# A change to a kernel

A Trainium2 kernel in raw Bass. Each change is traced through the code before it is run; then its result is given, and at the end why.

## The inputs

From the reference program:

~~~python
kernel_name = 'mk_dlrm_tower_d1_rec_r8_98f66c'
~~~

The reference program's inputs, by name, type and shape:

~~~text
r_dense_t: float32 [512, 256]
ids: int32 [512, 26]
tbl_0: float32 [1000, 64]
tbl_1: float32 [1250, 64]
tbl_2: float32 [1000, 64]
tbl_3: float32 [1250, 64]
tbl_4: float32 [125000, 64]
tbl_5: float32 [1250, 64]
tbl_6: float32 [1250, 64]
tbl_7: float32 [125000, 64]
tbl_8: float32 [125000, 64]
tbl_9: float32 [1250, 64]
tbl_10: float32 [1000, 64]
tbl_11: float32 [12500, 64]
tbl_12: float32 [1000, 64]
tbl_13: float32 [1250, 64]
tbl_14: float32 [1000, 64]
tbl_15: float32 [1250, 64]
tbl_16: float32 [1250, 64]
tbl_17: float32 [12500, 64]
tbl_18: float32 [1250, 64]
tbl_19: float32 [1250, 64]
tbl_20: float32 [1250, 64]
tbl_21: float32 [1000, 64]
tbl_22: float32 [1250, 64]
tbl_23: float32 [1000, 64]
tbl_24: float32 [1250, 64]
tbl_25: float32 [1000, 64]
W_top1: float32 [768, 512]
b_top1: float32 [512]
W_top2: float32 [512, 256]
b_top2: float32 [256]
W_top3: float32 [256, 1]
L0_rec_Wd: float32 [128, 256]
L0_rec_gd: float32 [128]
L0_rec_bd: float32 [128]
L0_rec_Ws: float32 [128, 64]
L0_rec_gs: float32 [128]
L0_rec_bs: float32 [128]
L0_rec_Wsi: float32 [32, 26]
L0_rec_gsi: float32 [32]
L0_rec_bsi: float32 [32]
L0_rec_Wl: float32 [512, 528]
L0_rec_gl: float32 [512]
L0_rec_bl: float32 [512]
~~~

## The kernel

This version passes the check below. Parts that the changes do not touch are left out, as marked.

~~~python
from contextlib import ExitStack
import numpy as np
import concourse.bass as bass
from concourse import mybir
B = 512
NF = 26
D = 64
E = 128
P = 32
MAXD, USED = 512, 384
DD = 256
H1, H2 = 512, 256
EPS = 1e-5
BT = 128
ROUNDS = B // BT
TILES = BT * NF // 128
STARTS = [0, 4, 8, 10, 14, 18, 20, 24, TILES]
GROUPS = len(STARTS) - 1
GT = 4
BANK_B = 16
BANKS = BT // BANK_B
PATTERN = 13
HALF = 64
BLK = 4
CHUNKS = 5
QUARTERS = 4
ZB = BT // QUARTERS
ZS = BANK_B // QUARTERS
Z_COPIES = ((0, 3), (3, 6), (6, BANKS))
Z_LAST = {stop - 1: n for n, (start, stop) in enumerate(Z_COPIES)}
SUMS = P + 2
TOPK = (USED + DD) // 128
MIX = 1
PAIR = 4
STEPS = ROUNDS * GROUPS
LAST = ROUNDS - 1
SQUARES = [(jb, ib) for jb in range(P // 8) for ib in range(jb, P // 8)]
Z_AT = [SQUARES.index((jb, jb)) - jb for jb in range(P // 8)]
Z_ORDER = 3, 2, "sums", 1, 0
Z_PARTS = len(Z_ORDER)
Z_READY = 5, 5, 4, 4, 3
TURN_Z = {GROUPS + 3: Z_ORDER[:3], GROUPS + 4: Z_ORDER[3:]}
TURN_PAIRS = GROUPS + 5
TURNS = (4,), (0, 1, 2, 3)
LATE_TURNS = (4,), (2, 3), (0, 1)
LAYER1, LAYER2 = GROUPS + 5, GROUPS + 6
LAYERS = (4, 2), (3, 0, 1)
FIRST, FINAL = LATE_TURNS[0][0], LATE_TURNS[-1][-1]
STATS = GROUPS + 6
TURN_L = GROUPS + 8
TOP1 = {GROUPS + 9: (0, 1), GROUPS + 10: (2, 3)}
RELU1 = GROUPS + 10
TOP2 = GROUPS + 11
EARLY_OUT = BT * (LAST - 1)
OUT_STEP = STEPS - 4
POOL_SCALES = STEPS - 4, STEPS - 3, STEPS - 2
WARM = ()
QUIET = ()
def group_tiles(q):
    return list(range(STARTS[q], STARTS[q + 1]))
def bank_parts(m):
    n = BANK_B // 2
    mm, base = m % (BANKS // 2), PATTERN * (m // (BANKS // 2))
    parts = []
    for tt in range(n * NF * mm // HALF, (n * NF * (mm + 1) - 1) // HALF + 1):
        first, last = HALF * tt // NF, (HALF * tt + HALF - 1) // NF
        lo, hi = max(first, n * mm), min(last, n * mm + n - 1)
        parts.append((base + tt, tt, P * (lo - n * mm), P * (hi + 1 - n * mm), lo - first, hi + 1 - first))
    return parts
def last_bank(q):
    return max(m for m in range(BANKS) if any(p[0] in group_tiles(q) for p in bank_parts(m)))
assert all(bank_parts(m)[-1][0] in group_tiles(m) for m in range(BANKS))
VEC = {}
# ... lines 74 to 77 left out
NVEC = sum(n for _, n in VEC.values())
def dlrm_tower(nc, tbl, ids, base, ident, vecs, bs_row, ws_t, wsi_rows, places, slots, dense_t, wd_t, wl_chunks, picks, w1, w2, out):
    fp32, i32 = mybir.dt.float32, mybir.dt.int32
    ALU, ACT, AX = mybir.AluOpType, mybir.ActivationFunctionType, mybir.AxisListType
    ctx = ExitStack()
    with ctx:
        def sb(name, shape, dt=fp32):
            return ctx.enter_context(nc.sbuf_tensor(name, shape, dt))
        def ps(name, shape):
            return ctx.enter_context(nc.psum_tensor(name, shape, fp32))
        def sem(name):
            return ctx.enter_context(nc.semaphore(name))
        idx = sb("idx", [128, ROUNDS * TILES], i32)
        idx_base = sb("idx_base", [128, ROUNDS * TILES], i32)
        identity = sb("identity", [128, 128])
# ... lines 93 to 102 left out
        dense = sb("dense", [128, DD // 128, B])
        wd = sb("wd", [128, DD // 128, E])
# ... lines 105 to 113 left out
        def col(name, k=0, n=1):
            at = VEC[name][0] + k
            return vec[:, at:at + n]
        xn = sb("xn", [128, ROUNDS, E])
        x_stats = sb("x_stats", [128, ROUNDS, 6])
        x_mean_var = sb("x_mean_var", [128, ROUNDS, 2])
        x_std = sb("x_std", [128, ROUNDS])
        x_rstd = sb("x_rstd", [128, ROUNDS])
        x_t = sb("x_t", [128, B])
        emb = sb("emb", [128, TILES, D])
        emb_t = sb("emb_t", [128, 2, GT // 2, 128])
        u_sq = sb("u_sq", [128, 2, GT, E])
        u_var = sb("u_var", [128, 2, GT])
        u_std = sb("u_std", [128, 2, GT])
        u_rstd = sb("u_rstd", [128, 2, GT])
        u_norm = sb("u_norm", [128, TILES, E])
        y = sb("y", [128, 2, BANK_B, P])
        y_sq = sb("y_sq", [128, 2, BANK_B, P])
        y_var = sb("y_var", [128, 2, BANK_B])
        y_std = sb("y_std", [128, 2, BANK_B])
        y_rstd = sb("y_rstd", [128, 2, BANK_B])
        x_sum = sb("x_sum", [128, ROUNDS, 2])
        rows = sb("rows", [128, BT, P + 2])
        z_raw = sb("z_raw", [128, ZB, P + 1])
        z = sb("z", [128, CHUNKS * 128])
        z_t = sb("z_t", [128, CHUNKS, BT])
        stats = sb("stats", [128, 6])
        mean_var = sb("mean_var", [128, 2])
        carrier = sb("carrier", [128, 1])
        l_std = sb("l_std", [128, 1])
# ... lines 144 to 148 left out
        h2 = sb("h2", [128, H2 // 128, B])
        y_out = sb("y_out", [1, B])
        ps_u = ps("ps_u", [128, 2, 2, GT, E])
        ps_y = ps("ps_y", [128, 2, 512])
        ps_z = ps("ps_z", [128, 512])
        ps_p = ps("ps_p", [128, 512])
        ids_in, base_in, ident_in, vec_in, bs_in = (sem(n) for n in ("ids_in", "base_in", "ident_in", "vec_in", "bs_in"))
        ws_in, wsi_in, dense_in, wd_in = (sem(n) for n in ("ws_in", "wsi_in", "dense_in", "wd_in"))
        wl_in, pick_in, w1_in, w2_in = (sem(n) for n in ("wl_in", "pick_in", "w1_in", "w2_in"))
# ... lines 158 to 165 left out
        x_mm, x_stat, x_aggr, x_root, x_inv, x_norm, x_tr, x_ready = (
            sem(n) for n in ("x_mm", "x_stat", "x_aggr", "x_root", "x_inv", "x_norm", "x_tr", "x_ready"))
        emb_turned, emb_copied = sem("emb_turned"), sem("emb_copied")
        u_mm, u_squared, u_root, u_inv, u_scaled = (
            sem(n) for n in ("u_mm", "u_squared", "u_root", "u_inv", "u_scaled"))
        y_mm, y_shifted, y_squared, y_summed, y_root, y_inv, y_scaled = (
            sem(n) for n in ("y_mm", "y_shifted", "y_squared", "y_summed", "y_root", "y_inv", "y_scaled"))
# ... lines 173 to 176 left out
        h1_mm, h1_ready, h2_mm, h2_ready, out_mm, out_copied, stored = (
            sem(n) for n in ("h1_mm", "h1_ready", "h2_mm", "h2_ready", "out_mm", "out_copied", "stored"))
        rows_scaled = sem("rows_scaled")
# ... lines 180 to 182 left out
        h2_part = [sem(f"h2_part{c}") for c in range(H2 // 128)]
        def wait(eng, s, n):
            if n > 0:
                eng.wait_ge(s, n)
        def live(g):
            return 0 <= g < STEPS
        def round_at(s, lag):
            r = (s - lag) // GROUPS
            return r if (s - lag) % GROUPS == 0 and 0 <= r < LAST else None
        def due(s, lag):
            return round_at(s, lag) is not None
        def due_of(s, table):
            return [(round_at(s, lag), what) for lag, what in table.items() if due(s, lag)]
        def z_copy_of(m):
            return next(n for n, (start, stop) in enumerate(Z_COPIES) if start <= m < stop)
        def z_cols(slot):
            at = (P + 1) * (slot - ZS * Z_COPIES[z_copy_of(slot // ZS)][0])
            return slice(at, at + P + 1)
        def z_rows(jb):
            whole = z[:, :]
            return bass.AP(whole.tensor, whole.offset + 64 * Z_AT[jb], [list(whole.ap[0]), [8, 8], [64, P // 8], [1, 8]])
        def z_of_sums():
            whole = z[:, :]
            at = 64 * SQUARES.index((2, 2)) + 32
            return bass.AP(whole.tensor, whole.offset + at, [list(whole.ap[0]), [128, 2], [8, 4], [1, 4]])
        U00, U01, U10, U11 = (ps_u[:, g, k, :, :].rearrange("p k e -> p (k e)") for g in range(2) for k in range(2))
        Y0, Y1 = ps_y[:, 0, :], ps_y[:, 1, :]
        H1_BANKS = U10[:, 0:BT], U11[:, 0:BT], Y0[:, 0:BT], U01[:, 0:BT]
        Z_TURN_BANKS = Y1, ps_z[:, :], Y1
        L_TURN_BANKS = Y1[:, 0:BT], ps_z[:, 0:BT], ps_p[:, 0:BT]
        H2_BANKS = ps_z[:, 0:BT], Y1[:, 0:BT]
        def spare_bank(g):
            return ps_u[:, g % 2, 1, :, :].rearrange("p k e -> p (k e)")
        LAYER_K, DENSE_K = tuple(range(USED // 128)), tuple(range(USED // 128, TOPK))
        block = ctx.enter_context(nc.Block())
        @block.sync
        def _(sp):
            sp.dma_start(idx[:, :], ids).then_inc(ids_in, 16)
            sp.dma_start(idx_base[:, :], base).then_inc(base_in, 16)
            sp.dma_start(ws_raw[:, :], ws_t).then_inc(ws_in, 16)
            sp.dma_start(wsi_raw[:, :, :], wsi_rows).then_inc(wsi_in, 16)
            sp.dma_start(place[:, :, :], places).then_inc(wsi_in, 16)
            sp.dma_start(identity[:, :], ident).then_inc(ident_in, 16)
            sp.dma_start(wd[:, :, :], wd_t).then_inc(wd_in, 16)
            sp.dma_start(dense[:, :, :], dense_t).then_inc(dense_in, 16)
            sp.dma_start(vec[:, :], vecs).then_inc(vec_in, 16)
            sp.dma_start(bs_rep[:, :], bs_row).then_inc(bs_in, 16)
            sp.wait_ge(gathered[0], 16 * len(group_tiles(0)))
            sp.dma_start(pick[:, :, :, :], picks).then_inc(pick_in, 16)
            sp.dma_start(slot[:, :, :], slots).then_inc(slot_in, 16)
            sp.wait_ge(gathered[2], 16 * len(group_tiles(2)))
            sp.dma_start(wl[:, :, :], wl_chunks).then_inc(wl_in, 16)
            sp.wait_ge(gathered[4], 16 * len(group_tiles(4)))
            sp.dma_start(w_top1[:, :, :], w1).then_inc(w1_in, 16)
            sp.wait_ge(gathered[6], 16 * len(group_tiles(6)))
            sp.dma_start(w_top2[:, :, :], w2).then_inc(w2_in, 16)
            sp.wait_ge(out_copied, 3)
            sp.dma_start(out, y_out[:, :]).then_inc(stored, 16)
            sp.wait_ge(stored, 16)
        @block.gpsimd
        def _(pool):
            pool.wait_ge(idx_ready, 1)
            for t in range(ROUNDS):
                for q in range(GROUPS):
                    wait(pool, emb_turned, GROUPS * (t - 1) + q + 1)
                    for k in group_tiles(q):
                        g = TILES * t + k
                        pool.indirect_dma_start(
                            emb[:, k, :], None, tbl, bass.IndirectOffsetOnAxis(ap=idx[:, g:g + 1], axis=0),
                        ).then_inc(gathered[q], 16)
            for g in POOL_SCALES:
                b0 = BANK_B * (g % BANKS)
                pool.wait_ge(y_inv, g + 1)
                pool.wait_ge(z_mm, g + 1 - BANKS)
                nc.gpsimd.tensor_tensor(rows[:, b0:b0 + BANK_B, 2:P + 2], y[:, g % 2, :, :],
                                        y_rstd[:, g % 2, :].unsqueeze(2).broadcast_to([128, BANK_B, P]),
                                        ALU.mult).then_inc(rows_scaled, 1)
        @block.tensor
        def _(pe):
            def project_dense(rounds):
                pe.wait_ge(dense_in, 16)
                pe.wait_ge(wd_in, 16)
                for r in rounds:
                    for k in range(DD // 128):
                        mm = nc.tensor.matmul(ps_p[:, E * r:E * (r + 1)], dense[:, k, BT * r:BT * (r + 1)], wd[:, k, :],
                                              start=(k == 0), stop=(k == DD // 128 - 1))
                if rounds[-1] == LAST:
                    mm.then_inc(x_mm, 1)
            def turn_dense():
                pe.wait_ge(x_norm, 1)
                for r in range(ROUNDS):
                    mm = nc.tensor.transpose(ps_p[:, BT * r:BT * (r + 1)], xn[:, r, :], identity[:, :])
                mm.then_inc(x_tr, 1)
            def bias_row():
                pe.wait_ge(bs_in, 16)
                pe.wait_ge(wsi_step, 3)
                nc.tensor.matmul(ps_z[:, 0:P], bs_rep[:, :], wsi[0:NF, 0, 0, :], start=True, stop=True).then_inc(shift_mm, 1)
            def sum_dense():
                pe.wait_ge(x_ready, 1)
                pe.wait_ge(filled, 2)
                for r in range(ROUNDS):
                    mm = nc.tensor.matmul(ps_p[:, r:r + 1], x_t[:, BT * r:BT * (r + 1)], rows[:, 0, 0:1],
                                          start=True, stop=True)
                mm.then_inc(sx_mm, 1)
            def weights_of_sums(chunks):
                if chunks[0] == 0:
                    pe.wait_ge(sx_ready, 1)
                    pe.wait_ge(wl_in, 16)
                    pe.wait_ge(mix_step, 3 * CHUNKS)
                for c in chunks:
                    nc.tensor.matmul(ps_p[0:SUMS, :], sum_mix[:, c, :], wl[:, c, :], start=(c == 0),
                                     stop=(c == CHUNKS - 1)).then_inc(sum_mm, 1)
            def place_sums(c):
                pe.wait_ge(wl_sum_ready, 1)
                pe.wait_ge(slot_in, 16)
                if c == CHUNKS - 1:
                    pe.wait_ge(wl_scaled, CHUNKS - 1)
                nc.tensor.matmul(ps_p[:, :], slot[:, c - (CHUNKS - 2), :], wl_sum[:, :], start=True,
                                 stop=True).then_inc(placed_mm, 1)
            def turn_gathers(g):
                r, q = divmod(g, GROUPS)
                pe.wait_ge(gathered[q], 16 * len(group_tiles(q)) * (r + 1))
                wait(pe, u_scaled, g - 1)
                wait(pe, emb_copied, g)
                for i, k in enumerate(group_tiles(q)[::2]):
                    mm = nc.tensor.transpose(ps_u[:, g % 2, 0, 2 + i, :],
                                             emb[:, k:k + 2, :].rearrange("p k d -> p (k d)"), identity[:, :])
                mm.then_inc(emb_turned, 1)
            def project(g):
                pe.wait_ge(emb_copied, g + 1)
                if due(g, TURN_PAIRS):
                    pe.wait_ge(zt_copied, len(TURNS) * round_at(g, TURN_PAIRS) + 1)
                for i in range(len(group_tiles(g % GROUPS)) // 2):
                    for half in range(2):
                        rows_of = slice(D * half, D * (half + 1))
                        mm = nc.tensor.matmul(ps_u[:, g % 2, half, i, :], emb_t[rows_of, g % 2, i, :], ws_c[rows_of, :],
                                              start=True, stop=True)
                mm.then_inc(u_mm, 1)
            def mix_features(g):
                pe.wait_ge(u_scaled, g + 1)
                wait(pe, y_shifted, g)
                parts = bank_parts(g % BANKS)
                for n, (tile, tt, lo, hi, b0, b1) in enumerate(parts):
                    for w in range(2):
                        rows_of = slice(HALF * w, HALF * (w + 1))
                        mm = nc.tensor.matmul(ps_y[:, w, lo:hi], u_norm[rows_of, tile, :], wsi[rows_of, tt, b0:b1, :],
                                              start=(n == 0), stop=(n == len(parts) - 1), skip_group_check=True)
                mm.then_inc(y_mm, 1)
            def pairs(g):
                r, m = divmod(g, BANKS)
                if g in POOL_SCALES:
                    pe.wait_ge(rows_scaled, g - POOL_SCALES[0] + 1)
                else:
                    pe.wait_ge(y_scaled, min(g, POOL_SCALES[0]) + 1)
                if m == 0:
                    pe.wait_ge(x_placed, r + 1)
                if m in (start for start, _ in Z_COPIES):
                    wait(pe, z_copied, len(Z_COPIES) * r + z_copy_of(m))
                for b in range(BANK_B * m, BANK_B * (m + 1)):
                    quarter, bb = b % QUARTERS, b // QUARTERS
# ... lines 343 to 345 left out
            def turn_pairs(r, chunks, bank):
                pe.wait_ge(z_ready, Z_PARTS * r + max(Z_READY[c] for c in chunks))
                for i, c in enumerate(chunks):
                    mm = nc.tensor.transpose(bank[:, BT * i:BT * (i + 1)], z[:, 128 * c:128 * (c + 1)], identity[:, :])
                mm.then_inc(z_turned, 1)
            def interaction_layer(r, chunks, bank):
                for c in chunks:
                    if c == FIRST:
                        pe.wait_ge(wl_scaled, CHUNKS)
                    mm = nc.tensor.matmul(bank, z_t[:, c, :], wl[:, c, :], start=(c == FIRST), stop=(c == FINAL))
                if chunks[-1] == FINAL:
                    mm.then_inc(l_mm, 1)
            def turn_layer(r, bank):
                pe.wait_ge(l_scaled, r + 1)
                for c in range(USED // 128):
                    mm = nc.tensor.transpose(bank[:, BT * c:BT * (c + 1)], l_norm[:, 128 * c:128 * (c + 1)], identity[:, :])
                mm.then_inc(l_turned, 1)
            def late_turn_layer():
                for c in range(USED // 128):
                    pe.wait_ge(l_scaled, LAST + c + 1)
                    nc.tensor.transpose(L_TURN_BANKS[c], l_norm[:, 128 * c:128 * (c + 1)], identity[:, :]).then_inc(l_turned, 1)
            def top1(r, chunks):
                if chunks[0] == 0:
# ... lines 369 to 378 left out
            def top2(r):
                pe.wait_ge(w2_in, 16)
                pe.wait_ge(h1_ready, r + 1)
                for c in range(H2 // 128):
                    for k in range(H1 // 128):
                        mm = nc.tensor.matmul(ps_p[:, BT * c:BT * (c + 1)], w_top2[:, k, 128 * c:128 * (c + 1)],
                                              h1[:, k, :], start=(k == 0), stop=(k == H1 // 128 - 1))
                mm.then_inc(h2_mm, 1)
            def last_but_one_top1_dense():
                pe.wait_ge(u_scaled, STEPS - 1)
                pe.wait_ge(w1_in, 16)
                for c in range(H1 // 128):
# ... lines 391 to 395 left out
            def last_but_one_top1(chunks):
                pe.wait_ge(lt_ready, LAST)
                for c in chunks:
                    for k in LAYER_K:
                        mm = nc.tensor.matmul(U00[:, BT * c:BT * (c + 1)], w_top1[:, k, 128 * c:128 * (c + 1)], l_t[:, k, :],
                                              start=False, stop=(k == LAYER_K[-1]), skip_group_check=True)
                if chunks[-1] == H1 // 128 - 1:
                    mm.then_inc(h1_mm, 1)
            def last_but_one_top2():
                pe.wait_ge(w2_in, 16)
                pe.wait_ge(h1_ready, LAST)
                for c in range(H2 // 128):
                    for k in range(H1 // 128):
                        mm = nc.tensor.matmul(U00[:, BT * c:BT * (c + 1)], w_top2[:, k, 128 * c:128 * (c + 1)],
                                              h1[:, k, :], start=(k == 0), stop=(k == H1 // 128 - 1))
                mm.then_inc(h2_mm, 1)
            def late_top1_dense(chunks):
                pe.wait_ge(u_scaled, STEPS)
                if 2 in chunks:
                    pe.wait_ge(y_shifted, STEPS)
# ... lines 416 to 419 left out
            def late_top1():
                for k in LAYER_K:
                    pe.wait_ge(lt_part[k], 1)
                    for c in range(H1 // 128):
                        mm = nc.tensor.matmul(H1_BANKS[c], w_top1[:, k, 128 * c:128 * (c + 1)], l_t[:, k, :], start=False,
                                              stop=(k == LAYER_K[-1]))
                        if k == LAYER_K[-1]:
                            mm.then_inc(late_h1_mm, 1)
            def late_top2():
                for k in range(H1 // 128):
                    pe.wait_ge(h1_part[k], 1)
                    for c in range(H2 // 128):
                        mm = nc.tensor.matmul(H2_BANKS[c], w_top2[:, k, 128 * c:128 * (c + 1)], h1_late[:, k, :],
                                              start=(k == 0), stop=(k == H1 // 128 - 1))
                        if k == H1 // 128 - 1:
                            mm.then_inc(late_h2_mm, 1)
            def output(row, b0, b1):
                for k in range(H2 // 128):
                    mm = nc.tensor.matmul(row, col("w3", k), h2[:, k, b0:b1], start=(k == 0), stop=(k == H2 // 128 - 1))
                mm.then_inc(out_mm, 1)
            def keep_warm(g):
                wait(pe, u_scaled, g - 1)
                nc.tensor.matmul(spare_bank(g), identity[:, :], dense[:, 0, :], start=True, stop=True)
            def stages_ahead_of_projection(s):
                if due(s, TURN_PAIRS):
                    r = round_at(s, TURN_PAIRS)
                    if r > 0:
                        pe.wait_ge(h2_ready, r)
                    else:
                        pe.wait_ge(wl_scaled, CHUNKS)
                    if s == OUT_STEP + 1:
                        pe.wait_ge(out_copied, 1)
                    turn_pairs(r, TURNS[0], spare_bank(s))
                    turn_pairs(r, TURNS[1], ps_p[:, :])
                if due(s, LAYER2):
                    interaction_layer(round_at(s, LAYER2), LAYERS[1], ps_p[:, :])
                if due(s, TURN_L):
                    turn_layer(round_at(s, TURN_L), ps_p[:, :])
                for r, chunks in due_of(s, TOP1):
                    top1(r, chunks)
                if due(s, TOP2):
                    top2(round_at(s, TOP2))
            def stages_behind_mixing(s):
                if due(s, LAYER1):
                    r = round_at(s, LAYER1)
                    pe.wait_ge(zt_copied, len(TURNS) * (r + 1))
                    interaction_layer(r, LAYERS[0], ps_p[:, :])
                if s == 0:
                    project_dense((2, 3))
                    bias_row()
                if s == 1:
                    turn_dense()
                if s == 2:
                    sum_dense()
                if s == 4:
                    weights_of_sums((0, 1))
                if s == 5:
                    weights_of_sums((2, 3))
                if s == 6:
                    weights_of_sums((4,))
                if s == 7:
                    place_sums(3)
                if s == 9:
                    place_sums(4)
                if s == OUT_STEP:
                    pe.wait_ge(h2_ready, LAST - 1)
                    pe.wait_ge(u_scaled, s)
                    output(spare_bank(s + 1)[0:1, EARLY_OUT:2 * EARLY_OUT], 0, EARLY_OUT)
                if s in WARM or s >= GROUPS and s % GROUPS in QUIET:
                    keep_warm(s + 1)
            def step(s):
                turn_gathers(s)
                if live(s - PAIR):
                    pairs(s - PAIR)
                stages_ahead_of_projection(s)
                project(s)
                if live(s - MIX):
                    mix_features(s - MIX)
                stages_behind_mixing(s)
            pe.wait_ge(ident_in, 16)
            pe.wait_ge(ws_step, 3)
            project_dense((0, 1))
            for s in range(STEPS - 2):
                step(s)
            turn_gathers(STEPS - 2)
            pairs(STEPS - 6)
            project(STEPS - 2)
            mix_features(STEPS - 3)
            turn_gathers(STEPS - 1)
            pairs(STEPS - 5)
            project(STEPS - 1)
# ... lines 511 to 536 left out
            last_but_one_top2()
            late_top2()
            pe.wait_ge(h2_ready, LAST)
            output(U00[0:1, BT * (LAST - 1):BT * LAST], EARLY_OUT, BT * LAST)
            for c in range(H2 // 128):
                pe.wait_ge(h2_part[c], 1)
            output(ps_p[0:1, BT * LAST:], BT * LAST, B)
        @block.scalar
        def _(act):
            act.wait_ge(filled, 1)
            nc.scalar.activation(l_std[:, :], eps[:, :], ACT.Sqrt)
            def root_dense():
                act.wait_ge(x_aggr, ROUNDS)
                nc.scalar.activation(x_std[:, :], x_mean_var[:, :, 1], ACT.Sqrt, bias=eps[:, :]).then_inc(x_root, 1)
            def scale_dense():
                act.wait_ge(vec_in, 16)
                act.wait_ge(x_tr, 1)
                nc.scalar.activation(x_t[:, :], ps_p[:, :], ACT.Identity, bias=col("bd"), scale=col("gd")).then_inc(x_ready, 1)
            def copy_bias_row():
                act.wait_ge(shift_mm, 1)
                nc.scalar.copy(shift[:, :, :], ps_z[:, 0:P].unsqueeze(1).broadcast_to([128, BANK_B // 2, P])).then_inc(shift_ready, 1)
            def copy_dense_sums():
                act.wait_ge(sx_mm, 1)
                nc.scalar.copy(x_sum[:, :, 0], ps_p[:, 0:ROUNDS]).then_inc(sx_ready, 1)
            def copy_weights_of_sums():
                act.wait_ge(sum_mm, CHUNKS)
                nc.scalar.copy(wl_sum[:, :], ps_p[0:SUMS, :]).then_inc(wl_sum_ready, 1)
            def copy_gathers(g):
                n = len(group_tiles(g % GROUPS)) // 2
                act.wait_ge(emb_turned, g + 1)
                wait(act, u_mm, g - 1)
                nc.scalar.copy(emb_t[:, g % 2, 0:n, :], ps_u[:, g % 2, 0, 2:2 + n, :]).then_inc(emb_copied, 1)
            def square_u(g):
                act.wait_ge(u_mm, g + 1)
                for k in range(len(group_tiles(g % GROUPS))):
                    a = nc.scalar.activation(u_sq[:, g % 2, k, :], ps_u[:, g % 2, k % 2, k // 2, :], ACT.Square,
                                             accum_out=u_var[:, g % 2, k:k + 1])
                a.then_inc(u_squared, 1)
            def root_u(g):
                n = len(group_tiles(g % GROUPS))
                act.wait_ge(u_squared, g + 1)
                wait(act, u_inv, g - 1)
                nc.scalar.activation(u_std[:, g % 2, 0:n], u_var[:, g % 2, 0:n], ACT.Sqrt, bias=eps[:, :],
                                     scale=1.0 / E).then_inc(u_root, 1)
            def square_y(g):
                act.wait_ge(y_shifted, g + 1)
                wait(act, y_summed, g - 1)
                nc.scalar.activation(y_sq[:, g % 2, :, :], y[:, g % 2, :, :], ACT.Square).then_inc(y_squared, 1)
            def root_y(g):
                act.wait_ge(y_summed, g + 1)
                wait(act, y_inv, g - 1)
                nc.scalar.activation(y_std[:, g % 2, :], y_var[:, g % 2, :], ACT.Sqrt, bias=eps[:, :],
                                     scale=1.0 / P).then_inc(y_root, 1)
            def place_x(r):
                act.wait_ge(x_ready, 1)
                wait(act, z_mm, BANKS * r)
                nc.scalar.copy(rows[:, :, 1].rearrange("e (s q) -> e s q", q=QUARTERS),
                               x_t[:, BT * r:BT * (r + 1)].rearrange("e (q s) -> e s q", q=QUARTERS)).then_inc(x_placed, 1)
            def copy_z(g):
# ... lines 596 to 598 left out
                if n == 0:
                    wait(act, z_ready, Z_PARTS * r)
                slots = slice(ZS * Z_COPIES[n][0], ZS * Z_COPIES[n][1])
                width = (slots.stop - slots.start) * (P + 1)
                nc.scalar.copy(z_raw[:, slots, :], ps_z[:, 0:width].rearrange("p (b j) -> p b j", j=P + 1)).then_inc(z_copied, 1)
            def copy_pairs(r, n, chunks, bank):
                act.wait_ge(z_turned, len(TURNS) * r + n + 1)
                wait(act, l_mm, r)
                width = BT * len(chunks)
                nc.scalar.copy(z_t[:, chunks[0]:chunks[-1] + 1, :],
                               bank[:, 0:width].rearrange("p (k b) -> p k b", b=BT)).then_inc(zt_copied, 1)
            def root_l(r):
                act.wait_ge(l_aggr, r + 1)
                nc.scalar.activation(l_std[:, :], mean_var[:, 1:2], ACT.Sqrt, bias=eps[:, :]).then_inc(l_root, 1)
            def scale_l(r, bank):
                act.wait_ge(l_turned, r + 1)
                wait(act, h1_mm, r)
                for c in range(USED // 128):
                    a = nc.scalar.activation(l_t[:, c, :], bank[:, BT * c:BT * (c + 1)], ACT.Identity, bias=col("bl", c),
                                             scale=col("gl", c))
                a.then_inc(lt_ready, 1)
            def relu1(r, bank=ps_p):
                act.wait_ge(h1_mm, r + 1)
                wait(act, h2_mm, r)
                for c in range(H1 // 128):
                    a = nc.scalar.activation(h1[:, c, :], bank[:, BT * c:BT * (c + 1)], ACT.Relu, bias=col("b1", c))
                a.then_inc(h1_ready, 1)
            def relu2(r, bank=ps_p):
                act.wait_ge(h2_mm, r + 1)
                for c in range(H2 // 128):
                    a = nc.scalar.activation(h2[:, c, BT * r:BT * (r + 1)], bank[:, BT * c:BT * (c + 1)],
                                             ACT.Relu, bias=col("b2", c))
                a.then_inc(h2_ready, 1)
            def late_scale_l(c):
                act.wait_ge(l_turned, LAST + c + 1)
                nc.scalar.activation(l_t[:, c, :], L_TURN_BANKS[c], ACT.Identity, bias=col("bl", c),
                                     scale=col("gl", c)).then_inc(lt_part[c], 1)
            def late_relu1(c):
                act.wait_ge(late_h1_mm, c + 1)
                nc.scalar.activation(h1_late[:, c, :], H1_BANKS[c], ACT.Relu, bias=col("b1", c)).then_inc(h1_part[c], 1)
            def late_relu2(c):
                act.wait_ge(late_h2_mm, c + 1)
                nc.scalar.activation(h2[:, c, BT * LAST:], H2_BANKS[c], ACT.Relu, bias=col("b2", c)).then_inc(h2_part[c], 1)
            def step(s):
                copy_gathers(s)
                if s == OUT_STEP + 1:
                    act.wait_ge(out_mm, 1)
                    nc.scalar.copy(y_out[:, 0:EARLY_OUT], spare_bank(s)[0:1, EARLY_OUT:2 * EARLY_OUT]).then_inc(out_copied, 1)
                if due(s, TURN_PAIRS):
                    r = round_at(s, TURN_PAIRS)
                    copy_pairs(r, 0, TURNS[0], spare_bank(s))
                    copy_pairs(r, 1, TURNS[1], ps_p[:, :])
                if live(s - MIX - 1):
                    square_y(s - MIX - 1)
                if live(s - PAIR) and (s - PAIR) % BANKS in Z_LAST:
                    copy_z(s - PAIR)
                if s % GROUPS == PAIR - 1:
                    place_x(s // GROUPS)
                if due(s, TURN_L):
                    scale_l(round_at(s, TURN_L), ps_p[:, :])
                if due(s, RELU1):
                    relu1(round_at(s, RELU1))
                square_u(s)
                root_u(s)
                if live(s - MIX - 1):
                    root_y(s - MIX - 1)
                if due(s, STATS):
                    root_l(round_at(s, STATS))
                if due(s, TOP2):
                    relu2(round_at(s, TOP2))
                if s == 0:
                    root_dense()
                    copy_bias_row()
                if s == 1:
                    scale_dense()
                if s == 2:
                    copy_dense_sums()
                if s == 6:
                    copy_weights_of_sums()
# ... lines 678 to 699 left out
                copy_pairs(LAST, n, chunks, Z_TURN_BANKS[n])
            root_l(LAST)
            late_scale_l(0)
            late_scale_l(2)
            relu1(LAST - 1, U00)
            late_relu1(0)
            late_relu1(2)
            relu2(LAST - 1, U00)
            late_relu2(0)
            act.wait_ge(out_mm, 3)
            nc.scalar.copy(y_out[:, BT * LAST:], ps_p[0:1, BT * LAST:]).then_inc(out_copied, 1)
        @block.vector
        def _(dve):
            nc.vector.memset(eps[:, :], EPS).then_inc(filled, 1)
            nc.vector.memset(rows[:, :, 0], 1.0).then_inc(filled, 1)
            nc.vector.memset(x_sum[:, :, 1], 1.0).then_inc(filled, 1)
            dve.wait_ge(ids_in, 16)
            dve.wait_ge(base_in, 16)
            nc.vector.tensor_tensor(idx[:, :], idx[:, :], idx_base[:, :], ALU.add).then_inc(idx_ready, 1)
            dve.wait_ge(ws_in, 16)
            nc.vector.tensor_reduce(ws_mean[:, :], ws_raw[:, :], AX.X, ALU.add).then_inc(ws_step, 1)
# ... lines 721 to 724 left out
            def place_wsi():
                dve.wait_ge(wsi_in, 32)
                nc.vector.tensor_reduce(wsi_mean[:, :], wsi_raw[:, :, :], AX.X, ALU.add).then_inc(wsi_step, 1)
                dve.wait_ge(wsi_step, 1)
                nc.vector.scalar_tensor_tensor(wsi_raw[:, :, :], wsi_mean[:, :].unsqueeze(2).broadcast_to([128, PATTERN, P]),
                                               -1.0 / P, wsi_raw[:, :, :], ALU.mult, ALU.add).then_inc(wsi_step, 1)
                dve.wait_ge(wsi_step, 2)
# ... lines 732 to 735 left out
            def norm_dense():
                dve.wait_ge(x_mm, 1)
                for r in range(ROUNDS):
                    nc.vector.bn_stats(x_stats[:, r, :], ps_p[:, E * r:E * (r + 1)]).then_inc(x_stat, 1)
                for r in range(ROUNDS):
                    dve.wait_ge(x_stat, r + 1)
                    nc.vector.bn_aggr(x_mean_var[:, r, :], x_stats[:, r, :]).then_inc(x_aggr, 1)
            def scale_dense():
                dve.wait_ge(x_root, 1)
                nc.vector.reciprocal(x_rstd[:, :], x_std[:, :]).then_inc(x_inv, 1)
                dve.wait_ge(x_inv, 1)
                for r in range(ROUNDS):
# ... lines 748 to 765 left out
            def scale_wl(chunks):
                for c in chunks:
                    dve.wait_ge(sum_mm, c + 1)
                    nc.vector.tensor_scalar(wl[:, c, :], wl[:, c, :], gb[:, 3, c:c + 1], None, ALU.mult).then_inc(wl_scaled, 1)
            def scale_wl_beside_sums(c):
                dve.wait_ge(sum_mm, c + 1)
                dve.wait_ge(placed_mm, c - (CHUNKS - 2) + 1)
                nc.vector.scalar_tensor_tensor(wl[:, c, :], wl[:, c, :], gb[:, 3, c:c + 1], ps_p[:, :], ALU.mult,
                                               ALU.add).then_inc(wl_scaled, 1)
            def invert_u(g):
                n = len(group_tiles(g % GROUPS))
                dve.wait_ge(u_root, g + 1)
                nc.vector.reciprocal(u_rstd[:, g % 2, 0:n], u_std[:, g % 2, 0:n]).then_inc(u_inv, 1)
            def scale_u(g):
                r, q = divmod(g, GROUPS)
                n, k = len(group_tiles(q)), STARTS[q]
                dve.wait_ge(u_inv, g + 1)
                wait(dve, y_mm, BANKS * (r - 1) + last_bank(q) + 1)
                rstd = u_rstd[:, g % 2, 0:n].rearrange("p (i h) -> p h i", h=2)
                nc.vector.tensor_tensor(u_norm[:, k:k + n, :].rearrange("p (i h) e -> p h i e", h=2),
                                        ps_u[:, g % 2, :, 0:n // 2, :],
                                        rstd.unsqueeze(3).broadcast_to([128, 2, n // 2, E]), ALU.mult).then_inc(u_scaled, 1)
            def shift_y(g):
                dve.wait_ge(y_mm, g + 1)
                if g - 2 in POOL_SCALES:
                    dve.wait_ge(rows_scaled, g - 1 - POOL_SCALES[0])
                else:
                    wait(dve, y_scaled, g - 1)
                nc.vector.scalar_tensor_tensor(y[:, g % 2, :, :].rearrange("e (w b) p -> e w (b p)", w=2), ps_y[:, :, 0:BANK_B // 2 * P], col("gs"),
                                               shift[:, :, :].rearrange("e b p -> e (b p)").unsqueeze(1).broadcast_to([128, 2, BANK_B // 2 * P]),
                                               ALU.mult, ALU.add).then_inc(y_shifted, 1)
            def sum_y(g):
                dve.wait_ge(y_squared, g + 1)
                wait(dve, y_root, g - 1)
                nc.vector.tensor_reduce(y_var[:, g % 2, :], y_sq[:, g % 2, :, :], AX.X, ALU.add).then_inc(y_summed, 1)
            def invert_y(g):
                dve.wait_ge(y_root, g + 1)
                if g - 2 in POOL_SCALES:
                    dve.wait_ge(rows_scaled, g - 1 - POOL_SCALES[0])
                nc.vector.reciprocal(y_rstd[:, g % 2, :], y_std[:, g % 2, :]).then_inc(y_inv, 1)
            def scale_y(g):
                b0 = BANK_B * (g % BANKS)
                dve.wait_ge(y_inv, g + 1)
                wait(dve, z_mm, g + 1 - BANKS)
                nc.vector.tensor_tensor(rows[:, b0:b0 + BANK_B, 2:P + 2],
                                        y[:, g % 2, :, :], y_rstd[:, g % 2, :].unsqueeze(2).broadcast_to([128, BANK_B, P]),
                                        ALU.mult).then_inc(y_scaled, 1)
            def turn_z(r, part):
                if part == Z_ORDER[0]:
                    dve.wait_ge(z_copied, len(Z_COPIES) * (r + 1))
                    wait(dve, z_turned, len(TURNS) * r)
                elif part == "sums":
                    dve.wait_ge(z_ready, Z_PARTS * r + 2)
                    dve.wait_ge(sx_ready, 1)
                else:
                    dve.wait_ge(z_ready, Z_PARTS * r + Z_ORDER.index(part) - (1 if part == 1 else 0))
                if part == "sums":
                    nc.vector.transpose(z_of_sums(), z_raw[:, :, 0])
                    at = 64 * SQUARES.index((2, 2)) + 24
                    nc.vector.tensor_copy(z[:, at:at + 2], x_sum[:, r, :]).then_inc(z_ready, 1)
                else:
                    nc.vector.transpose(z_rows(part), z_raw[:, :, 1 + 8 * part:9 + 8 * part].rearrange(
                        "p b j -> p j b")).then_inc(z_ready, 1)
            def stats_l(r, bank):
                dve.wait_ge(l_mm, r + 1)
                nc.vector.bn_stats(stats[:, :], bank).then_inc(l_stat, 1)
                dve.wait_ge(l_stat, r + 1)
                nc.vector.memset(carrier[:, :], 0.0)
                nc.vector.bn_aggr(mean_var[:, :], stats[:, :]).then_inc(l_aggr, 1)
            def scale_l(r, bank):
                dve.wait_ge(l_root, r + 1)
                nc.vector.reciprocal(l_rstd[:, :], l_std[:, :]).then_inc(l_inv, 1)
                dve.wait_ge(l_inv, r + 1)
                nc.vector.tensor_scalar(l_norm[:, :], bank[:, 0:USED], mean_var[:, 0:1], l_rstd[:, :], ALU.subtract,
                                        ALU.mult).then_inc(l_scaled, 1)
            def late_scale_l(bank):
                dve.wait_ge(l_root, LAST + 1)
                nc.vector.reciprocal(l_rstd[:, :], l_std[:, :]).then_inc(l_inv, 1)
                dve.wait_ge(l_inv, LAST + 1)
                for c in range(USED // 128):
                    nc.vector.tensor_scalar(l_norm[:, 128 * c:128 * (c + 1)], bank[:, 128 * c:128 * (c + 1)], mean_var[:, 0:1],
                                            l_rstd[:, :], ALU.subtract, ALU.mult).then_inc(l_scaled, 1)
            def late_place_l(c):
                dve.wait_ge(l_turned, LAST + c + 1)
                nc.vector.tensor_scalar(l_t[:, c, :], L_TURN_BANKS[c], col("gl", c), col("bl", c), ALU.mult,
                                        ALU.add).then_inc(lt_part[c], 1)
            def late_relu1(c):
                dve.wait_ge(late_h1_mm, c + 1)
                nc.vector.tensor_scalar(h1_late[:, c, :], H1_BANKS[c], col("b1", c), 0.0, ALU.add, ALU.max).then_inc(h1_part[c], 1)
            def late_relu2(c):
                dve.wait_ge(late_h2_mm, c + 1)
                nc.vector.tensor_scalar(h2[:, c, BT * LAST:], H2_BANKS[c], col("b2", c), 0.0, ALU.add,
                                        ALU.max).then_inc(h2_part[c], 1)
            def step(s):
                if live(s - MIX - 1):
                    shift_y(s - MIX - 1)
                if live(s - 1):
                    invert_u(s - 1)
                    scale_u(s - 1)
                if live(s - MIX - 2):
                    invert_y(s - MIX - 2)
                    scale_y(s - MIX - 2)
                if live(s - MIX - 1):
                    sum_y(s - MIX - 1)
                if due(s, STATS):
                    stats_l(round_at(s, STATS), ps_p[:, :])
                for r, parts in due_of(s, TURN_Z):
                    for part in parts:
                        turn_z(r, part)
                if due(s, STATS + 1):
                    scale_l(round_at(s, STATS + 1), ps_p[:, :])
                if s == 0:
                    norm_dense()
                    scale_dense()
                    dve.wait_ge(vec_in, 16)
                    dve.wait_ge(shift_ready, 1)
                if s == 1:
                    mix_gsi_bsi()
                if s == 5:
                    scale_wl((0, 1))
                if s == 6:
                    scale_wl((2,))
                if s == 7:
                    scale_wl_beside_sums(3)
                if s == 9:
                    scale_wl_beside_sums(4)
# ... lines 892 to 916 left out
            scale_l(LAST - 1, ps_p[:, :])
            for part in Z_ORDER:
                turn_z(LAST, part)
            stats_l(LAST, ps_p[:, :])
            late_scale_l(ps_p[:, :])
            late_place_l(1)
            late_relu1(1)
            late_relu1(3)
            late_relu2(1)
            dve.wait_ge(out_mm, 2)
            nc.vector.tensor_copy(y_out[:, EARLY_OUT:BT * LAST], U00[0:1, BT * (LAST - 1):BT * LAST]).then_inc(out_copied, 1)
def stream_rows():
    at = HALF * np.arange(TILES)[:, None] + np.arange(128)[None, :] % HALF
    t, n = at // NF, at % NF
    half = np.broadcast_to(np.arange(128)[None, :] // HALF, at.shape)
    sample = BANK_B * (t // (BANK_B // 2)) + BANK_B // 2 * half + t % (BANK_B // 2)
    return sample, n
def rows_of_wsi(wsi):
    _, n = stream_rows()
    return np.ascontiguousarray(wsi.T[n[:PATTERN]].transpose(1, 0, 2))
def sample_places():
    out = np.zeros((128, PATTERN, BLK), np.float32)
    for tt in range(PATTERN):
        for r in range(128):
            out[r, tt, (HALF * tt + r % HALF) // NF - HALF * tt // NF] = 1
    return out
def sum_slots():
    out = np.zeros((SUMS, 2, 128), np.float32)
    for n in range(SUMS):
        c, j, i = (n // 16, 4 + n % 16 // 4, n % 4) if n < P else (0, 3, n - P)
        assert j > i
        out[n, c, 64 + 8 * j + i] = 1
    return out
# ... lines 950 to 958 left out
def kernel(**inputs):
# ... lines 960 to 964 left out
    def by_row(x):
        x = x.reshape(ROUNDS, QUARTERS, ZB, NF).transpose(0, 2, 1, 3).reshape(ROUNDS, BT, NF)
        sample, n = stream_rows()
        return np.ascontiguousarray(x[:, sample, n].reshape(ROUNDS * TILES, 128).T)
    def columns(x, n):
        return x.reshape(n, 128).T
    def k_major(x):
        return np.ascontiguousarray(x.reshape(-1, 128, x.shape[1]).transpose(1, 0, 2))
# ... lines 973 to 992 left out
    arrays = {
        "tbl": np.concatenate(tables, axis=0),
        "ids": by_row(a["ids"]),
        "base": by_row(np.tile(starts, (B, 1))),
        "ident": np.eye(128, dtype=np.float32),
        "vecs": np.concatenate([small[n] for n in VEC], axis=1),
        "bs_row": np.tile(a["L0_rec_bs"][None, :], (NF, 1)),
# ... lines 1000 to 1012 left out
    for name, x in arrays.items():
        arrays[name] = np.ascontiguousarray(x)
        args.append(nc.dram_tensor(name, x.shape, mybir.dt.from_np(x.dtype), kind="ExternalInput").ap())
    args.append(nc.dram_tensor("out", (1, B), mybir.dt.float32, kind="ExternalOutput").ap())
# ... lines 1017 to 1020 left out
~~~

## The check

Each version is built for the chip and then run in the instruction-level simulator with its race detector on. The run must end, and the outputs must be finite and agree with the reference within bounds. A version can fail by a data race, a semaphore race, a deadlock, NaN or inf, wrong values, a read of memory that it has not written, or a refusal by the build. The simulator fills memory that was never written with NaN and refuses most reads of bytes that still belong to an earlier tile.

## Change 1, to the kernel above

~~~diff
--- before.py
+++ after.py
@@ -54,8 +54,6 @@
 EARLY_OUT = BT * (LAST - 1)
 OUT_STEP = STEPS - 4
 POOL_SCALES = STEPS - 4, STEPS - 3, STEPS - 2
-WARM = ()
-QUIET = ()
 def group_tiles(q):
     return list(range(STARTS[q], STARTS[q + 1]))
 def bank_parts(m):
@@ -131,7 +129,7 @@
         y_sq = sb("y_sq", [128, 2, BANK_B, P])
         y_var = sb("y_var", [128, 2, BANK_B])
         y_std = sb("y_std", [128, 2, BANK_B])
-        y_rstd = sb("y_rstd", [128, 2, BANK_B])
+        y_rstd_late = sb("y_rstd_late", [128, 2, BANK_B])
         x_sum = sb("x_sum", [128, ROUNDS, 2])
         rows = sb("rows", [128, BT, P + 2])
         z_raw = sb("z_raw", [128, ZB, P + 1])
@@ -211,6 +209,10 @@
         Z_TURN_BANKS = Y1, ps_z[:, :], Y1
         L_TURN_BANKS = Y1[:, 0:BT], ps_z[:, 0:BT], ps_p[:, 0:BT]
         H2_BANKS = ps_z[:, 0:BT], Y1[:, 0:BT]
+        def y_rstd(g):
+            if g in POOL_SCALES:
+                return y_rstd_late[:, g % 2, :]
+            return ps_u[:, g % 2, 1, 3, E - BANK_B:E]
         def spare_bank(g):
             return ps_u[:, g % 2, 1, :, :].rearrange("p k e -> p (k e)")
         LAYER_K, DENSE_K = tuple(range(USED // 128)), tuple(range(USED // 128, TOPK))
@@ -218,13 +220,10 @@
         @block.sync
         def _(sp):
             sp.dma_start(idx[:, :], ids).then_inc(ids_in, 16)
-            sp.dma_start(idx_base[:, :], base).then_inc(base_in, 16)
             sp.dma_start(ws_raw[:, :], ws_t).then_inc(ws_in, 16)
+            sp.dma_start(identity[:, :], ident).then_inc(ident_in, 16)
             sp.dma_start(wsi_raw[:, :, :], wsi_rows).then_inc(wsi_in, 16)
             sp.dma_start(place[:, :, :], places).then_inc(wsi_in, 16)
-            sp.dma_start(identity[:, :], ident).then_inc(ident_in, 16)
-            sp.dma_start(wd[:, :, :], wd_t).then_inc(wd_in, 16)
-            sp.dma_start(dense[:, :, :], dense_t).then_inc(dense_in, 16)
             sp.dma_start(vec[:, :], vecs).then_inc(vec_in, 16)
             sp.dma_start(bs_rep[:, :], bs_row).then_inc(bs_in, 16)
             sp.wait_ge(gathered[0], 16 * len(group_tiles(0)))
@@ -255,19 +254,18 @@
                 pool.wait_ge(y_inv, g + 1)
                 pool.wait_ge(z_mm, g + 1 - BANKS)
                 nc.gpsimd.tensor_tensor(rows[:, b0:b0 + BANK_B, 2:P + 2], y[:, g % 2, :, :],
-                                        y_rstd[:, g % 2, :].unsqueeze(2).broadcast_to([128, BANK_B, P]),
+                                        y_rstd(g).unsqueeze(2).broadcast_to([128, BANK_B, P]),
                                         ALU.mult).then_inc(rows_scaled, 1)
         @block.tensor
         def _(pe):
-            def project_dense(rounds):
+            def project_dense():
                 pe.wait_ge(dense_in, 16)
                 pe.wait_ge(wd_in, 16)
-                for r in rounds:
+                for r in range(ROUNDS):
                     for k in range(DD // 128):
                         mm = nc.tensor.matmul(ps_p[:, E * r:E * (r + 1)], dense[:, k, BT * r:BT * (r + 1)], wd[:, k, :],
                                               start=(k == 0), stop=(k == DD // 128 - 1))
-                if rounds[-1] == LAST:
-                    mm.then_inc(x_mm, 1)
+                mm.then_inc(x_mm, 1)
             def turn_dense():
                 pe.wait_ge(x_norm, 1)
                 for r in range(ROUNDS):
@@ -303,10 +301,14 @@
                 r, q = divmod(g, GROUPS)
                 pe.wait_ge(gathered[q], 16 * len(group_tiles(q)) * (r + 1))
                 wait(pe, u_scaled, g - 1)
+                wait(pe, y_scaled, min(g - MIX - 2, POOL_SCALES[0]))
                 wait(pe, emb_copied, g)
                 for i, k in enumerate(group_tiles(q)[::2]):
-                    mm = nc.tensor.transpose(ps_u[:, g % 2, 0, 2 + i, :],
-                                             emb[:, k:k + 2, :].rearrange("p k d -> p (k d)"), identity[:, :])
+                    for half in range(2):
+                        rows_of = slice(HALF * half, HALF * (half + 1))
+                        mm = nc.tensor.transpose(ps_u[:, g % 2, half, 2, HALF * i:HALF * (i + 1)],
+                                                 emb[rows_of, k:k + 2, :].rearrange("p k d -> p (k d)"),
+                                                 identity[rows_of, rows_of])
                 mm.then_inc(emb_turned, 1)
             def project(g):
                 pe.wait_ge(emb_copied, g + 1)
@@ -437,9 +439,6 @@
                 for k in range(H2 // 128):
                     mm = nc.tensor.matmul(row, col("w3", k), h2[:, k, b0:b1], start=(k == 0), stop=(k == H2 // 128 - 1))
                 mm.then_inc(out_mm, 1)
-            def keep_warm(g):
-                wait(pe, u_scaled, g - 1)
-                nc.tensor.matmul(spare_bank(g), identity[:, :], dense[:, 0, :], start=True, stop=True)
             def stages_ahead_of_projection(s):
                 if due(s, TURN_PAIRS):
                     r = round_at(s, TURN_PAIRS)
@@ -449,6 +448,7 @@
                         pe.wait_ge(wl_scaled, CHUNKS)
                     if s == OUT_STEP + 1:
                         pe.wait_ge(out_copied, 1)
+                    pe.wait_ge(emb_copied, s + 1)
                     turn_pairs(r, TURNS[0], spare_bank(s))
                     turn_pairs(r, TURNS[1], ps_p[:, :])
                 if due(s, LAYER2):
@@ -464,9 +464,6 @@
                     r = round_at(s, LAYER1)
                     pe.wait_ge(zt_copied, len(TURNS) * (r + 1))
                     interaction_layer(r, LAYERS[0], ps_p[:, :])
-                if s == 0:
-                    project_dense((2, 3))
-                    bias_row()
                 if s == 1:
                     turn_dense()
                 if s == 2:
@@ -484,9 +481,9 @@
                 if s == OUT_STEP:
                     pe.wait_ge(h2_ready, LAST - 1)
                     pe.wait_ge(u_scaled, s)
-                    output(spare_bank(s + 1)[0:1, EARLY_OUT:2 * EARLY_OUT], 0, EARLY_OUT)
-                if s in WARM or s >= GROUPS and s % GROUPS in QUIET:
-                    keep_warm(s + 1)
+                    pe.wait_ge(y_scaled, s - MIX - 1)
+                    output(ps_u[0:1, (s + 1) % 2, 0, 3, :], 0, BT)
+                    output(ps_u[0:1, (s + 1) % 2, 1, 3, :], BT, EARLY_OUT)
             def step(s):
                 turn_gathers(s)
                 if live(s - PAIR):
@@ -496,9 +493,10 @@
                 if live(s - MIX):
                     mix_features(s - MIX)
                 stages_behind_mixing(s)
+            project_dense()
+            bias_row()
             pe.wait_ge(ident_in, 16)
             pe.wait_ge(ws_step, 3)
-            project_dense((0, 1))
             for s in range(STEPS - 2):
                 step(s)
             turn_gathers(STEPS - 2)
@@ -543,6 +541,9 @@
             output(ps_p[0:1, BT * LAST:], BT * LAST, B)
         @block.scalar
         def _(act):
+            act.dma_start(idx_base[:, :], base).then_inc(base_in, 16)
+            act.dma_start(wd[:, :, :], wd_t).then_inc(wd_in, 16)
+            act.dma_start(dense[:, :, :], dense_t).then_inc(dense_in, 16)
             act.wait_ge(filled, 1)
             nc.scalar.activation(l_std[:, :], eps[:, :], ACT.Sqrt)
             def root_dense():
@@ -565,7 +566,8 @@
                 n = len(group_tiles(g % GROUPS)) // 2
                 act.wait_ge(emb_turned, g + 1)
                 wait(act, u_mm, g - 1)
-                nc.scalar.copy(emb_t[:, g % 2, 0:n, :], ps_u[:, g % 2, 0, 2:2 + n, :]).then_inc(emb_copied, 1)
+                nc.scalar.copy(emb_t[:, g % 2, 0:n, :].rearrange("p i (h r) -> p h i r", h=2),
+                               ps_u[:, g % 2, :, 2, 0:HALF * n].rearrange("p h (i r) -> p h i r", r=HALF)).then_inc(emb_copied, 1)
             def square_u(g):
                 act.wait_ge(u_mm, g + 1)
                 for k in range(len(group_tiles(g % GROUPS))):
@@ -642,8 +644,9 @@
             def step(s):
                 copy_gathers(s)
                 if s == OUT_STEP + 1:
-                    act.wait_ge(out_mm, 1)
-                    nc.scalar.copy(y_out[:, 0:EARLY_OUT], spare_bank(s)[0:1, EARLY_OUT:2 * EARLY_OUT]).then_inc(out_copied, 1)
+                    act.wait_ge(out_mm, 2)
+                    nc.scalar.copy(y_out[:, 0:EARLY_OUT].rearrange("o (h b) -> o h b", h=2),
+                                   ps_u[0:1, s % 2, :, 3, :]).then_inc(out_copied, 1)
                 if due(s, TURN_PAIRS):
                     r = round_at(s, TURN_PAIRS)
                     copy_pairs(r, 0, TURNS[0], spare_bank(s))
@@ -706,7 +709,7 @@
             late_relu1(2)
             relu2(LAST - 1, U00)
             late_relu2(0)
-            act.wait_ge(out_mm, 3)
+            act.wait_ge(out_mm, 4)
             nc.scalar.copy(y_out[:, BT * LAST:], ps_p[0:1, BT * LAST:]).then_inc(out_copied, 1)
         @block.vector
         def _(dve):
@@ -802,13 +805,13 @@
                 dve.wait_ge(y_root, g + 1)
                 if g - 2 in POOL_SCALES:
                     dve.wait_ge(rows_scaled, g - 1 - POOL_SCALES[0])
-                nc.vector.reciprocal(y_rstd[:, g % 2, :], y_std[:, g % 2, :]).then_inc(y_inv, 1)
+                nc.vector.reciprocal(y_rstd(g), y_std[:, g % 2, :]).then_inc(y_inv, 1)
             def scale_y(g):
                 b0 = BANK_B * (g % BANKS)
                 dve.wait_ge(y_inv, g + 1)
                 wait(dve, z_mm, g + 1 - BANKS)
                 nc.vector.tensor_tensor(rows[:, b0:b0 + BANK_B, 2:P + 2],
-                                        y[:, g % 2, :, :], y_rstd[:, g % 2, :].unsqueeze(2).broadcast_to([128, BANK_B, P]),
+                                        y[:, g % 2, :, :], y_rstd(g).unsqueeze(2).broadcast_to([128, BANK_B, P]),
                                         ALU.mult).then_inc(y_scaled, 1)
             def turn_z(r, part):
                 if part == Z_ORDER[0]:
@@ -923,7 +926,7 @@
             late_relu1(1)
             late_relu1(3)
             late_relu2(1)
-            dve.wait_ge(out_mm, 2)
+            dve.wait_ge(out_mm, 3)
             nc.vector.tensor_copy(y_out[:, EARLY_OUT:BT * LAST], U00[0:1, BT * (LAST - 1):BT * LAST]).then_inc(out_copied, 1)
 def stream_rows():
     at = HALF * np.arange(TILES)[:, None] + np.arange(128)[None, :] % HALF
~~~

### Trace

1. Hunks in order.
 - `WARM`, `QUIET`, `keep_warm`: removed, with their call.
 - SBUF `y_rstd` becomes `y_rstd_late`. A function `y_rstd(g)` gives SBUF for g in `POOL_SCALES` (28, 29, 30), else `ps_u[:, g % 2, 1, 3, E - BANK_B:E]`, columns 496..511 of bank U01 or U11.
 - `idx_base`, `wd` and `dense` loads move from the SP queue to ACT; `identity` moves earlier.
 - `project_dense` covers all rounds, and `bias_row` moves ahead of step 0.
 - `turn_gathers`: a new `y_scaled` wait, and half-row transposes into k=2 of both halves. `copy_gathers` follows that layout.
 - `turn_pairs` gets a wait on `emb_copied`.
 - The early output is split over both banks at k=3. `out_mm` counts move up by one.
 - `invert_y`, `scale_y` and the Pool multiply use `y_rstd(g)`.

2. Removed names. `keep_warm` was reached only under `s in WARM or ... QUIET`, both empty, so no wait goes with it. Printed uses of the old `y_rstd[...]` are all converted.

3. Startup. Does `idx_base` still arrive before the add? ACT issues `act.dma_start(idx_base...)` first, and DVE keeps `dve.wait_ge(base_in, 16)`. `project_dense` waits on `dense_in` and `wd_in`; these DMAs are issued before ACT's first wait. `identity` is first used after `pe.wait_ge(ident_in, 16)`.

4. Can `bias_row` ahead of step 0 hang? It waits for `bs_in` and `wsi_step` 3. DVE's step 0 waits for `shift_ready`, which follows `bias_row`, so the `wsi` work must come earlier on DVE. The `place_wsi` call is left out. `x_mm` is raised before `bias_row`, so even `norm_dense` would not wait on it. No cycle appears in the printed lines.

5. Transposes. Group 0 has four tiles: i=0,1 with k=0,2. Input `emb[0:64, k:k+2, :]` is [64,128], identity [64,64], output [128,64] at columns 64i of k=2. The second half starts at partition 64 for both input and identity. The two row tiles write different banks (half 0 and half 1), which the PSUM page of the Trainium skill requires of different row tiles in flight together. The copy reads `p h (i r)` and writes `emb_t` as `(h r)`, so row 64h+r lands at its place. A two-tile group has n=1 and 64 columns per bank. Shapes agree.

6. Bank hand-over for `turn_gathers`. It now also writes half 1. Take g=4: `u_scaled` 3 covers groups 0..2, and `y_scaled` min(1, 28)=1 covers y group 0, whose reciprocal sits in U01. Take g=16: `y_scaled` 13 covers groups 0..12, and the next parity-0 user, group 14, is inverted in DVE step 17 behind `scale_u(16)`. Take g=31: min(28, 28)=28 covers group 27, the last one before the pool groups. `scale_y(27)` rests on PE work no later than step 29 and on `scale_u(29)`, so no cycle shows.

7. Does DVE's `invert_y(g)` meet PE or ACT in its bank mid-loop? In step s it writes bank parity (s-1)%2 after `scale_u(s-1)`, which lies behind `u_inv`, `u_root` and `u_squared`. PE has finished `project(s-1)` and ACT its squares. PE's next use of that parity is `turn_gathers(s+1)`, held by step 6. This closes.

8. `turn_pairs` into the spare bank, k=0. The new `pe.wait_ge(emb_copied, s + 1)` ends ACT's read of that bank's k=2. `project` then waits for `zt_copied`. The data at k=3 is not overwritten by a start flag, since `first_mm` clears bits only.

9. Early output at s=28 writes bank parity 1, k=3. `u_scaled` 28 covers group 27; `y_scaled` 26 covers group 25. Group 27's reciprocal comes in DVE step 30 behind `scale_u(29)`, hence behind ACT's `square_u(29)`, which follows the copy of `y_out`. At s=29 TURN_PAIRS is due (29-13=16), so PE takes `pe.wait_ge(out_copied, 1)` ahead of `project(29)`: the copy and the matmuls do not share the bank. Counts: two `out_mm` here, then 3 for U00 and 4 at the end; the waits read 2, 3 and 4.

10. Operand legality. Pool gets `y_rstd(g)` only for 28..30, in SBUF, as GpSimd must. DVE writes fp32 to PSUM, and `scale_y` has one PSUM input, with `y` in SBUF. The `y_inv` wait orders the read behind the write.

11. The tail. Group 31 is not in `POOL_SCALES`, so `y_rstd(31)` is U11, columns 496..511. Who else uses U11 then? `H1_BANKS = U10[:, 0:BT], U11[:, 0:BT], Y0[:, 0:BT], U01[:, 0:BT]`, and `late_top1_dense` fills these banks. Its printed waits are `pe.wait_ge(u_scaled, STEPS)` and, for chunk 2, `pe.wait_ge(y_shifted, STEPS)`. Neither names `y_scaled`.

12. Does one of these waits imply that group 31's reciprocal is done? `invert_y(31)` needs `y_root` 32, behind `y_summed`, `y_squared`, `y_shifted` 32 and `y_mm` 32. `mix_features(31)` itself waits for `u_scaled` 32. So `u_scaled` 32 comes well before DVE writes U11, and even `y_shifted` 32 comes before it. Neither wait closes this.

13. Could PE program order close it? `pairs(31)` waits for `y_scaled` min(31, 28)+1 = 29, which covers `scale_y(31)`. A dense call behind `pairs(31)` would be safe. The body and call sites are left out. Yet behind `pairs(31)` both waits in `late_top1_dense` would be redundant, since `y_scaled` 29 lies after both. The separate waits fit a call that fills PE's idle time during the last y chain. With such a call, PE writes U11 while DVE writes and reads its last 16 columns, with no order between them.

14. Disjoint columns do not help: the Trainium skill's PSUM page says two engines on one bank and quadrant collide whichever columns they touch. U01 has no such exposure, because groups 28 and 30 use SBUF. U00 and U10 hold no reciprocal.

15. Weighing. Startup, transposes, early output and steady-state hand-over close on printed waits. The remaining fault is `y_rstd(31)` in U11 beside the late first-layer matmuls, whose guards predate that use. It depends on a hidden call order, but the printed waits point to the unsafe order. The forecast is a PSUM bank conflict between TensorE and VectorE at the end of the run.

Verdict before the run: it fails with a data race (chance of passing: 36 in 100).

### Result

The version failed with a data race.

~~~text
PsumBankConflict: PSUM bank conflict (core 0): PE WRITE(ps_u) and the earlier DVE WRITE(ps_u) both use PSUM bank 3, partitions 0-31, and nothing orders them: the earlier instruction is DVE instruction #269 and engine PE is only synchronized with DVE instructions through #264.
Prior Instruction I-3217 : DVE Reciprocal wait:S[rows_scaled]>=2 out=[dt.float32@ps_u_set+2032:[[2048, 128], [1, 16]]] in=[dt.float32@y_std_set+16:[[32, 128], [1, 16]]]  update:S[y_inv]++1
Current Instruction I-1828 :  PE Matmult out=[dt.float32@ps_u_set+1536:[[2048, 128], [1, 128]]] in=[dt.float32@dense_set+384:[[1024, 128], [1, 128]], dt.float32@w_top1_set+1664:[[2560, 128], [1, 128]]] start_tensor_calc=True stop_tensor_calc=False tile_size=(128, 128) tile_position=(0, 0) 
~~~

## Trying a fix

Steps 11 to 13 found this fault. The Reciprocal at `ps_u` offset 2032 is `invert_y(31)`; the PE write at 1536 is chunk 1 of `late_top1_dense` in U11. Group 31's reciprocal has to leave PSUM; the SBUF slot is already guarded by `rows_scaled` 2.

~~~diff
--- before.py
+++ after.py
@@ -211,5 +211,5 @@
         H2_BANKS = ps_z[:, 0:BT], Y1[:, 0:BT]
         def y_rstd(g):
-            if g in POOL_SCALES:
+            if g >= POOL_SCALES[0]:
                 return y_rstd_late[:, g % 2, :]
             return ps_u[:, g % 2, 1, 3, E - BANK_B:E]
~~~

Group 31 now uses `y_rstd_late[:, 1, :]`, so DVE's last reciprocal and multiply leave U11 to PE. The slot was group 29's, and `invert_y(31)` already waits for `rows_scaled` 2, which follows Pool's read of it. No tile grows and no count moves. The last reciprocal in U11 is then group 27's, covered by `y_scaled` 28 in `turn_gathers(31)`. A second fault in the left-out tail remains possible, but the printed waits show none. Chance of passing: 90 in 100.

The patched version passed the check.

The pass confirms that moving group 31's reciprocal to `y_rstd_late` removes the conflict; the patched version was not run on a chip. It cures the fault and adds no wait. It gives up the PSUM place for one group, while groups 0 to 27 keep theirs. Naming `late_top1_dense` rests partly on its left-out body. The pass does not prove the other hunks singly.

## Why change 1 failed

The deciding rule is on the Trainium skill's PSUM page: accesses of two engines to one bank and quadrant must be kept apart in time, even at disjoint columns.

Before the change `y_rstd` lay in SBUF, so the late dense matmuls met no reciprocal in U11 and needed no wait for one.

By that page an overlap on a chip raises `PSUM_COLLISION`, and the colliding VectorE write is mostly dropped; not run.

The trace in hindsight. The forecast was right. Steps 11, 12 and 14 decided it and hold. Step 13 rested on a guess, because the call sites of `late_top1_dense` are left out; the message settles it, since PE had no order with the reciprocal. Step 4 also leaned on the left-out `place_wsi` call, and the patched version, which keeps that startup order, ran to the end in the simulator. Its pass also showed no fault in the transposes or the early output. Step 7 is false at s=28: PE's next use of parity 1 there is the early output of its own step 28, not `turn_gathers(29)`. The waits named in step 9, `u_scaled` 28 and `y_scaled` 26, hold that use, so the order stands.

To carry over. When a small buffer moves from SBUF into spare columns of a PSUM bank, run its index to the last group. Check that every access by another engine to that bank and quadrant, at any column, is ordered before or after the new write and read, in the tail as well as in the loop.
